# A change to a kernel

A Trainium2 kernel in raw Bass. Each change is traced through the code before it is run; then its result is given, and at the end why.

## The inputs

From the reference program:

~~~python
kernel_name = 'mk_vit_tower_d1_tok_img256_r4_34f72c'
~~~

The reference program's inputs, by name, type and shape:

~~~text
x: float32 [16, 1, 128, 512]
L0_tok_W: float32 [64, 64]
L0_tok_b: float32 [64]
L0_tok_pos_embed: float32 [1, 1024, 64]
L0_attn_Wk: float32 [64, 64]
L0_attn_bk: float32 [64]
L0_attn_Wq: float32 [64, 64]
L0_attn_bq: float32 [64]
L0_attn_Wv: float32 [64, 64]
L0_attn_bv: float32 [64]
L0_attn_Wr: float32 [64, 64]
L0_attn_br: float32 [64]
L0_ffn_gate_w: float32 [64, 16]
L0_ffn_gate_b: float32 [16]
L0_ffn_w1: float32 [16, 64, 128]
L0_ffn_w2: float32 [16, 64, 128]
L0_ffn_w3: float32 [16, 128, 64]
~~~

## The kernel

This version passes the check below. Parts that the changes do not touch are left out, as marked.

~~~python
from contextlib import ExitStack
import concourse.bass as bass
from concourse import mybir
F32 = mybir.dt.float32
F32R = mybir.dt.float32r
U32 = mybir.dt.uint32
ACT = mybir.ActivationFunctionType
ALU = mybir.AluOpType
AX_X = mybir.AxisListType.X
P = 128
IMAGES, MELS, FRAMES = 16, 128, 512
PATCH = 8
E = 64
MP, FP = MELS // PATCH, FRAMES // PATCH
TOKENS = MP * FP
ROWS = TOKENS // E
HEAD = 8
EXPERTS, HIDDEN = 16, 128
EPS = 1e-5
PAIRS = IMAGES // 2
BLOCKS = TOKENS // P
CHUNK = 512
TILES = CHUNK // P
CHUNKS = 2 * TOKENS // CHUNK
SLOTS = CHUNKS * EXPERTS
EPAIRS = EXPERTS // 2
SHIFTED = FRAMES - PATCH + 1
SILUS, HIDS, GATED = 4, 4, 4
EARLY = 2
EMBED, ADD1, ADD_BIAS = 0, (0, 1), (26, 27)
MEAN1, CENTER1, SQUARE1, VAR1, SCALE1 = (7, 9), (8, 9), (9, 11), (10, 12), (10, 11)
QKV = tuple(range(14, 22))
QKV_OUT = QKV
KPART, KTURN, KMAX, KSPREAD, KSUB = (19, 23), 26, 25, 27, (28, 29)
QMAX, QCENTER = (20, 25), (23, 24)
EXPS, KSUM, CONTEXT, CMASK, MIX, MSCALE = 31, 32, 33, 33, 35, 36
QSUM, QSCALE, QTURN = (33, 34), (33, 35), (38, 39)
ATTENDED, ADD2 = (40, 42), (40, 42)
MEAN2, CENTER2, SQUARE2, VAR2, SCALE2 = (41, 42), (41, 44), (42, 47), (45, 47), (46, 49)
ROUTE = {1: 0, 2: 16, 3: 33, 0: 51}
Z_TURN, Z_HI, Z_LO, LOGITS, LOGITS_OUT = 0, 0, 0, 3, 3
TOP, SHARES, GATES, GATES_TURN, GATES_OUT = 4, 5, 6, 8, 8
FOLD = {0: 5, 1: 5, 2: 7, 3: 12}
FINISH = {0: 5, 1: 5, 2: 7, 3: 11}
def vit_kernel(nc, x, tok_w, tok_b, pos, wk, bk, wq, bq, wv, bv, wr, br, gate_w, gate_b, w1, w2, w3, out):
    embed_dram = nc.dram_tensor("embed_scratch", (2, TOKENS, E), F32, kind="Internal").ap()
    gates_dram = nc.dram_tensor("gates_scratch", (2, EXPERTS, CHUNK), F32, kind="Internal").ap()
    with ExitStack() as ctx:
        def sb(name, shape, dt=F32):
            return ctx.enter_context(nc.sbuf_tensor(name, shape, dt))
        def bank(name):
            return ctx.enter_context(nc.psum_tensor(name, [P, 512], F32))
        def sem(name):
            return ctx.enter_context(nc.semaphore(name))
# ... lines 55 to 78 left out
        emb = sb("emb", [P, BLOCKS, 2, E])
        hx = sb("hx", [P, TOKENS])
        squares = sb("squares", [P, TOKENS])
        stats = [[sb(f"stats{n}_{k}", [P, 2 * BLOCKS]) for k in range(5)] for n in range(2)]
        qkv = sb("qkv", [P, BLOCKS, 3 * P])
        kpart = sb("kpart", [P, 2, P])
        kmax = sb("kmax", [P, 1])
        kdiag = sb("kdiag", [P, P])
        qmax = sb("qmax", [P, BLOCKS, 2 * E // HEAD])
        qsum = sb("qsum", [P, BLOCKS, 2 * E // HEAD])
        qinv = sb("qinv", [P, BLOCKS, 2 * E // HEAD])
        ksum = sb("ksum", [P, TILES, P])
        ctxT = sb("ctxT", [P, P])
        kinv = sb("kinv", [P, 1])
        mix = sb("mix", [P, P])
        qsT = sb("qsT", [P, TOKENS])
        h2 = sb("h2", [P, BLOCKS, 2, E])
        z = sb("z", [P, BLOCKS, 2, E])
        zs = [sb(f"zs{n}", [P, CHUNK], F32R) for n in range(CHUNKS)]
        residual = [sb(f"residual{n}", [P, TILES, E]) for n in range(CHUNKS)]
        logits_lo = sb("logits_lo", [P, TILES, EXPERTS])
        logits = sb("logits", [P, TILES, EXPERTS])
        top = sb("top", [P, TILES, 8])
        top_id = sb("top_id", [P, TILES, 8], U32)
        margin = sb("margin", [P, TILES])
        half_tanh = sb("half_tanh", [P, TILES])
        share = [sb(f"share{n}", [P, TILES]) for n in range(2)]
        hot = [sb(f"hot{n}", [P, TILES, EXPERTS]) for n in range(2)]
        weighted = [sb(f"weighted{n}", [P, TILES, EXPERTS]) for n in range(2)]
        gates = sb("gates", [P, TILES, EXPERTS])
        gatesT = sb("gatesT", [TILES * EXPERTS, P])
        gate_rows = [sb(f"gate_rows{n}", [P, EPAIRS, CHUNK]) for n in range(2)]
        silu = [sb(f"silu{n}", [P, CHUNK]) for n in range(SILUS)]
        hid = [sb(f"hid{n}", [P, CHUNK]) for n in range(HIDS)]
        gated = [sb(f"gated{n}", [P, CHUNK]) for n in range(GATED)]
        acc = [sb(f"acc{n}", [P, CHUNK]) for n in range(2)]
        result = [sb(f"result{n}", [P, TILES, E]) for n in range(2)]
        h1_ps = [bank(f"h1_ps{n}") for n in range(2)]
        h2_ps = [bank(f"h2_ps{n}") for n in range(2)]
        y_ps = bank("y_ps")
        tail_ps = bank("tail_ps")
        att_ps = [bank(f"att_ps{n}") for n in range(2)]
        passed = sem("passed")
        tok_w_loaded = sem("tok_w_loaded")
        embed_in = sem("embed_in")
        small_in = sem("small_in")
        experts_in = sem("experts_in")
        pool_const = sem("pool_const")
        setup_perm = sem("setup_perm")
        setup_turned = sem("setup_turned")
        setup_zero = sem("setup_zero")
        setup_done = sem("setup_done")
        positions_ready = sem("positions_ready")
        split_hi = sem("split_hi")
        experts_hi = sem("experts_hi")
        experts_ready = sem("experts_ready")
        rows_in = sem("rows_in")
        emb_ps_ready = sem("emb_ps_ready")
        emb_ready = sem("emb_ready")
        emb_stored = sem("emb_stored")
        hx_in = sem("hx_in")
        bias_added = sem("bias_added")
        sum_done = [sem(f"sum_done{n}") for n in range(2)]
        mean_ready = [sem(f"mean_ready{n}") for n in range(2)]
        centered = [sem(f"centered{n}") for n in range(2)]
        squared = [sem(f"squared{n}") for n in range(2)]
# ... lines 145 to 175 left out
        z_turned = sem("z_turned")
        z_hi = sem("z_hi")
        residual_kept = sem("residual_kept")
        z_split = sem("z_split")
        logits_ps_ready = sem("logits_ps_ready")
        logits_lo_ready = sem("logits_lo_ready")
        logits_ready = sem("logits_ready")
        top_ready = sem("top_ready")
        top_id_ready = sem("top_id_ready")
        margin_ready = sem("margin_ready")
        tanh_ready = sem("tanh_ready")
        shares_ready = sem("shares_ready")
        hot_ready = sem("hot_ready")
        weighted_ready = sem("weighted_ready")
        gates_ready = sem("gates_ready")
        gates_turned = sem("gates_turned")
        gatesT_ready = sem("gatesT_ready")
        gates_stored = sem("gates_stored")
        early_rows_in = [sem(f"early_rows_in{n}") for n in range(2)]
        gate_rows_in = [sem(f"gate_rows_in{n}") for n in range(2)]
        h1_done = sem("h1_done")
        h2_done = sem("h2_done")
        silu_done = sem("silu_done")
        hid_done = sem("hid_done")
        y_done = sem("y_done")
        gated_done = sem("gated_done")
        acc_done = sem("acc_done")
        folded = sem("folded")
        result_ready = sem("result_ready")
        result_out = [sem(f"result_out{n}") for n in range(2)]
        EMBED_DMAS = 1 + 1
        SMALL_DMAS = 8 + 1 + 6 + 2 + 1
        block = ctx.enter_context(nc.Block())
        def reuse(eng, last_use, count):
            if not isinstance(count, int) or count > 0:
                eng.wait_ge(last_use, count)
        def lone_wait(eng, signal, count):
            eng.wait_ge(signal, count)
            eng.sem_inc(passed, 1)
        def before(m, c):
            return (m, c - 1) if c else (m - 1, CHUNKS - 1)
        def projected(m, k):
            c, e = divmod(k, EXPERTS)
            if e % 2 == 0:
                return None
            if e >= 3:
                return m, c, (e - 3) // 2
            started = c > 0 or not isinstance(m, int) or m > 0
            return (*before(m, c), EPAIRS - 1) if started else None
        def place(c):
            t0 = c % (CHUNKS // 2) * TILES
            return c // (CHUNKS // 2), slice(t0, t0 + TILES)
        def split(m, c):
            return CHUNKS * m + (1, 3, 2, 4)[c]
        def uses(m, c):
            return CHUNKS // 2 * m + c // 2 + 1
        def for_slots(eng, attend, experts):
            for k in range(SLOTS):
                attend(0, k)
            for k in range(SLOTS):
                experts(0, k)
                attend(1, k)
            with eng.Fori(1, PAIRS - 1) as m:
                for k in range(SLOTS):
                    experts(m, k)
                    attend(m + 1, k)
            for k in range(SLOTS):
                experts(PAIRS - 1, k)
        def for_routes(m, k, route):
            for c in range(1, CHUNKS):
                if ROUTE[c] <= k < ROUTE[c] + EXPERTS:
                    route(m, c, k - ROUTE[c])
        @block.sync
        def _(sp):
            def load_rows(m):
                for b in range(2):
                    for i in range(PATCH):
                        row = x[2 * m + b, 0, i, :]
                        src = bass.AP(tensor=row.tensor, offset=row.offset,
                                      ap=[[1, PATCH], [PATCH * FRAMES, MP], [1, SHIFTED]])
                        p0 = b * E + i * PATCH
                        sp.dma_start(rows[p0:p0 + PATCH, :, 0:SHIFTED], src).then_inc(rows_in, 16)
            def spread_gates(m, c):
                n, ring = CHUNKS * m + c, c % 2
                lone_wait(sp, gatesT_ready, n + 1)
                sp.dma_start(gates_dram[ring].rearrange("e (t s) -> t e s", s=P),
                             gatesT[:, :]).then_inc(gates_stored, 16)
                lone_wait(sp, gates_stored, 16 * (n + 1))
                if not isinstance(n, int) or n > 1:
                    lone_wait(sp, gated_done, EPAIRS * (n - 1))
                for qs, rows_loaded in ((slice(0, EARLY), early_rows_in), (slice(EARLY, EPAIRS), gate_rows_in)):
                    for half in range(2):
                        src = gates_dram[ring].rearrange("(q a) t -> a q t", a=2)[half, qs]
                        sp.dma_start(gate_rows[ring][half * E:(half + 1) * E, qs, :],
                                     src.partition_broadcast(E)).then_inc(rows_loaded[ring], 16)
            def store(m, c):
                b, blocks = place(c)
                lone_wait(sp, result_ready, CHUNKS * m + c + 1)
                dst = out[2 * m + b, blocks.start * P:blocks.stop * P, :].rearrange("(t s) e -> s t e", s=P)
                sp.dma_start(dst, result[c % 2][:, :, :]).then_inc(result_out[c % 2], 16)
            def store_embedding(m):
                if not isinstance(m, int) or m > 0:
                    lone_wait(sp, attended, 2 * m)
                for u in range(2):
                    lone_wait(sp, emb_ready, 4 * m + 2 * u + 2)
                    for b in range(2):
                        dst = embed_dram[b, u * CHUNK:(u + 1) * CHUNK, :].rearrange("(t s) e -> s t e", s=P)
                        sp.dma_start(dst, emb[:, u * TILES:(u + 1) * TILES, b, :]).then_inc(emb_stored, 16)
            def load_channels(m):
                lone_wait(sp, emb_stored, 64 * (m + 1))
                for b in range(2):
                    sp.dma_start(hx[b * E:(b + 1) * E, :],
                                 embed_dram[b].rearrange("(c r) e -> c (r e)", r=ROWS)).then_inc(hx_in, 16)
            def pair(m, first, rows_left, pairs_left):
                if pairs_left:
                    store_embedding(m + 1)
                    load_channels(m + 1)
                if not first:
                    store(m - 1, 3)
                spread_gates(m, 1)
                if rows_left:
                    load_rows(m + 2)
                store(m, 0)
                spread_gates(m, 2)
                store(m, 1)
                spread_gates(m, 3)
                if pairs_left:
                    spread_gates(m + 1, 0)
                store(m, 2)
            def small(dst, src, loaded=small_in):
                sp.dma_start(dst, src).then_inc(loaded, 16)
            for d in range(2):
                small(tok_w_in[:, d, :], tok_w, tok_w_loaded)
            load_rows(0)
            small(emb_bias[:, :], tok_b.partition_broadcast(P), embed_in)
            small(pos_tok[:, :, :], pos[0].rearrange("(t s) e -> s t e", s=P), embed_in)
            for n, w in enumerate((wq, wk, wv, wr)):
                for d in range(2):
                    small(proj_in[:, n, d, :], w)
            store_embedding(0)
            for n, bias in enumerate((bq, bk, bv)):
                for d in range(2):
                    small(qkv_bias[:, n, d, :], bias.partition_broadcast(P))
            small(out_bias[:, :], br.partition_broadcast(P))
            load_channels(0)
            for d in range(2):
                small(gate_in[d * E:(d + 1) * E, :], gate_w)
            small(gate_bias[:, :], gate_b.partition_broadcast(P))
            for ring, w in enumerate((w1, w2)):
                for d in range(2):
                    raw = gate_rows[ring][d * E:(d + 1) * E, 0:4, :].rearrange("p a (b h) -> p (a b) h", h=HIDDEN)
                    sp.dma_start(raw, w.rearrange("e d h -> d e h")).then_inc(experts_in, 16)
            sp.dma_start(w3_sb[:, :, :], w3.rearrange("e h d -> h e d")).then_inc(experts_in, 16)
            load_rows(1)
            sp.wait_ge(experts_ready, 2)
            spread_gates(0, 0)
            pair(0, True, True, True)
            with sp.Fori(1, PAIRS - 2) as m:
                pair(m, False, True, True)
            pair(PAIRS - 2, False, False, True)
            pair(PAIRS - 1, False, False, False)
            store(PAIRS - 1, 3)
            for n in range(2):
                sp.wait_ge(result_out[n], 16 * PAIRS * CHUNKS // 2)
        @block.gpsimd
        def _(pool):
            gp = nc.gpsimd
            gp.memset(ident[:, :], 0.0).then_inc(pool_const, 1)
            gp.memset(fold[:, :], 0.0).then_inc(pool_const, 1)
            gp.memset(head_mask[:, :], 1.0).then_inc(pool_const, 1)
            gp.memset(ones[:, :], 1.0).then_inc(pool_const, 1)
            gp.memset(minus_half[:, :], -0.5).then_inc(pool_const, 1)
            gp.iota(expert_id[:, :], [[1, EXPERTS]], base=0, channel_multiplier=0,
                    allow_small_or_imprecise_dtypes=True).then_inc(pool_const, 1)
            pool.wait_ge(pool_const, 6)
            gp.affine_select(out=ident[:, :], in_=ident[:, :], compare_op=ALU.not_equal, fill=1.0,
                             base=0, pattern=[[-1, P]], channel_multiplier=1).then_inc(pool_const, 1)
            gp.affine_select(out=fold[:, :], in_=fold[:, :], compare_op=ALU.not_equal, fill=1.0,
                             base=0, pattern=[[-1, E]], channel_multiplier=1).then_inc(pool_const, 1)
            hm = head_mask[:, :].rearrange("p (g j) -> p g j", j=HEAD)
            gp.affine_select(out=hm, in_=hm, compare_op=ALU.is_ge, fill=0.0,
                             base=0, pattern=[[-HEAD, P // HEAD], [0, HEAD]], channel_multiplier=1).then_inc(pool_const, 1)
            pool.wait_ge(pool_const, 9)
            gp.affine_select(out=fold[:, :], in_=fold[:, :], compare_op=ALU.not_equal, fill=1.0,
                             base=-E, pattern=[[-1, E]], channel_multiplier=1).then_inc(pool_const, 1)
            gp.affine_select(out=hm, in_=hm, compare_op=ALU.is_ge, fill=0.0,
                             base=HEAD - 1, pattern=[[HEAD, P // HEAD], [0, HEAD]], channel_multiplier=-1).then_inc(pool_const, 1)
            hx_groups = hx[:, :].rearrange("p (g e) -> p g e", e=E)
            emb_groups = emb[:, :, :, :].rearrange("p t b e -> p (t b) e")
            h2_groups = h2[:, :, :, :].rearrange("p t b e -> p (t b) e")
            z_groups = z[:, :, :, :].rearrange("p t b e -> p (t b) e")
            q_heads = qkv[:, :, 0:P].rearrange("p t (g j) -> p t g j", j=HEAD)
            def norm_center(ln, m, u, dst, src):
                half = slice(u * BLOCKS, (u + 1) * BLOCKS)
                pool.wait_ge(mean_ready[ln], 2 * m + u + 1)
                mean = stats[ln][1][:, half].unsqueeze(2).broadcast_to([P, BLOCKS, E])
                gp.tensor_tensor(dst[:, half], src[:, half], mean, ALU.subtract).then_inc(centered[ln], 1)
            def norm_scale(ln, m, u, data):
                half = slice(u * BLOCKS, (u + 1) * BLOCKS)
                pool.wait_ge(var_ready[ln], 2 * m + u + 1)
                gp.tensor_tensor(stats[ln][4][:, half], stats[ln][3][:, half], minus_half[:, :],
                                 ALU.pow).then_inc(rstd_ready[ln], 1)
                pool.wait_ge(rstd_ready[ln], 2 * m + u + 1)
                rstd = stats[ln][4][:, half].unsqueeze(2).broadcast_to([P, BLOCKS, E])
                gp.tensor_tensor(data[:, half], data[:, half], rstd, ALU.mult).then_inc(normed[ln], 1)
            def attend(m, k):
                if k in CENTER1:
                    norm_center(0, m, CENTER1.index(k), hx_groups, hx_groups)
                if k in ADD_BIAS:
                    u = ADD_BIAS.index(k)
                    half = slice(u * BLOCKS, (u + 1) * BLOCKS)
                    if isinstance(m, int) and m == 0:
                        pool.wait_ge(small_in, 16 * SMALL_DMAS)
                    pool.wait_ge(emb_stored, 64 * (m + 1))
                    gp.tensor_tensor(emb_groups[:, half], emb_groups[:, half],
                                     out_bias[:, :].unsqueeze(1).broadcast_to([P, BLOCKS, E]), ALU.add).then_inc(bias_added, 1)
                if k in SCALE1:
                    norm_scale(0, m, SCALE1.index(k), hx_groups)
                if k in QKV_OUT and QKV_OUT.index(k) % 2 == 0:
                    t = QKV_OUT.index(k)
                    if isinstance(m, int) and m == 0 and t == 0:
                        pool.wait_ge(small_in, 16 * SMALL_DMAS)
                    pool.wait_ge(qkv_copied, BLOCKS // 2 * m + t // 2 + 1)
                    gp.tensor_tensor(qkv[:, t, :], qkv[:, t, :], qkv_bias[:, :, :, :].rearrange("p n d e -> p (n d e)"),
                                     ALU.add).then_inc(qkv_even, 1)
                for slots, signal, per_head, done in ((QCENTER, qmax_ready, qmax, q_shifted), (QSCALE, qinv_ready, qinv, q_ready)):
                    if k in slots:
                        u = slots.index(k)
                        half = slice(u * TILES, (u + 1) * TILES)
                        pool.wait_ge(signal, 2 * m + u + 1)
                        gp.tensor_tensor(q_heads[:, half], q_heads[:, half],
                                         per_head[:, half, :].unsqueeze(3).broadcast_to([P, TILES, P // HEAD, HEAD]),
                                         ALU.subtract if slots is QCENTER else ALU.mult).then_inc(done, 1)
                if k == KSUM:
                    pool.wait_ge(k_exp, m + 1)
                    reuse(pool, mix_ps_ready, m)
                    gp.tensor_tensor(ksum[:, :, :], qkv[:, 0:TILES, P:2 * P], qkv[:, TILES:BLOCKS, P:2 * P],
                                     ALU.add).then_inc(ksum_ready, 1)
                    pool.wait_ge(ksum_ready, 3 * m + 1)
                    gp.tensor_tensor(ksum[:, 0:2, :], ksum[:, 0:2, :], ksum[:, 2:4, :], ALU.add).then_inc(ksum_ready, 1)
                    pool.wait_ge(ksum_ready, 3 * m + 2)
                    gp.tensor_tensor(ksum[:, 0, :], ksum[:, 0, :], ksum[:, 1, :], ALU.add).then_inc(ksum_ready, 1)
                if k in CENTER2:
                    reuse(pool, z_turned, 2 * m)
                    norm_center(1, m, CENTER2.index(k), z_groups, h2_groups)
                if k in SCALE2:
                    norm_scale(1, m, SCALE2.index(k), z_groups)
            def accumulate(m, c, q):
                n = CHUNKS * m + c
                pool.wait_ge(gated_done, EPAIRS * n + q + 1)
                if q > 1:
                    pool.wait_ge(acc_done, (EPAIRS - 1) * n + q - 1)
                gp.tensor_tensor(acc[c % 2][:, :], acc[c % 2][:, :], gated[q % GATED][:, :],
                                 ALU.add).then_inc(acc_done, 1)
            def experts(m, k):
                at = projected(m, k)
                if at and at[2] > 0:
                    accumulate(*at)
            for_slots(pool, attend, experts)
            accumulate(PAIRS - 1, CHUNKS - 1, EPAIRS - 1)
        @block.scalar
        def _(act):
            sc = nc.scalar
            def route(m, c, step):
                n = CHUNKS * m + c
                b, blocks = place(c)
                if step == Z_HI:
                    if c < CHUNKS // 2:
                        act.wait_ge(z_turned, 2 * m + c + 1)
                        for i in range(2):
                            reuse(act, h2_done, EXPERTS * (n + 2 * i - CHUNKS + 1) if not isinstance(m, int) or m > 0 else 0)
                            img = slice(i * E, (i + 1) * E)
                            sc.activation(zs[c + 2 * i][img, :], tail_ps[img, :], ACT.Copy).then_inc(z_hi, 1)
                    reuse(act, result_ready, n - CHUNKS + 1)
                    sc.activation(residual[c][:, :, :], h2[:, blocks, b, :], ACT.Copy).then_inc(residual_kept, 1)
                if step == SHARES:
                    act.wait_ge(margin_ready, n + 1)
                    reuse(act, shares_ready, 2 * n)
                    sc.activation(half_tanh[:, :], margin[:, :], ACT.Tanh, scale=0.5).then_inc(tanh_ready, 1)
                if step == GATES_OUT:
                    act.wait_ge(gates_turned, n + 1)
                    reuse(act, gates_stored, 16 * n)
                    sc.activation(gatesT[:, :], tail_ps[0:TILES * EXPERTS, 0:P], ACT.Copy).then_inc(gatesT_ready, 1)
            def attend(m, k):
                if k in SQUARE1:
                    u = SQUARE1.index(k)
                    half = slice(u * CHUNK, (u + 1) * CHUNK)
                    act.wait_ge(centered[0], 2 * m + u + 1)
                    reuse(act, sq_sum_done[1], 2 * (m - 1) + u + 1 if not isinstance(m, int) or m > 0 else 0)
                    sc.activation(squares[:, half], hx[:, half], ACT.Square).then_inc(squared[0], 1)
                if k in QKV_OUT and QKV_OUT.index(k) % 2 == 0:
                    t = QKV_OUT.index(k)
                    act.wait_ge(qkv_ps_ready, BLOCKS * m + t + 1)
                    reuse(act, q_turned, 2 * m)
                    sc.activation(qkv[:, t, :], att_ps[0][:, 0:3 * P], ACT.Copy).then_inc(qkv_copied, 1)
                if k == EXPS:
# ... lines 472 to 475 left out
                if k in QTURN:
                    u = QTURN.index(k)
                    act.wait_ge(q_turned, 2 * m + u + 1)
                    reuse(act, attended, 2 * m)
                    sc.activation(qsT[:, u * CHUNK:(u + 1) * CHUNK], att_ps[u][:, :], ACT.Copy).then_inc(qsT_ready, 1)
                if k in SQUARE2:
# ... lines 482 to 488 left out
            def experts(m, k):
                g = SLOTS * m + k
                act.wait_ge(h1_done, g + 1)
                reuse(act, hid_done, g - SILUS + 1)
                sc.activation(silu[k % SILUS][:, :], h1_ps[k % 2][:, :], ACT.Silu).then_inc(silu_done, 1)
                for_routes(m, k, route)
            def attend_first(m, k):
                if isinstance(m, int) and m == 0 and k == KMAX:
                    act.wait_ge(experts_in, 16 * 5)
                    for raw, hi in zip(gate_rows, (w1_hi, w2_hi)):
                        sc.activation(hi[:, :, :], raw[:, 0:4, :].rearrange("p a (b h) -> p (a b) h", h=HIDDEN),
                                      ACT.Copy).then_inc(experts_hi, 1)
                attend(m, k)
            for_slots(act, attend_first, experts)
        @block.vector
        def _(dve):
# ... lines 505 to 519 left out
            ve.tensor_tensor(pos_tok[:, :, :], pos_tok[:, :, :],
                             emb_bias[:, :].unsqueeze(1).broadcast_to([P, BLOCKS, E]), ALU.add).then_inc(positions_ready, 1)
            def setup_rest():
                dve.wait_ge(small_in, 16 * SMALL_DMAS)
                ve.tensor_copy(gate_split[:, 0, :], gate_in[:, :]).then_inc(split_hi, 1)
                dve.wait_ge(split_hi, 1)
                ve.tensor_tensor(gate_split[:, 1, :], gate_in[:, :], gate_split[:, 0, :].bitcast(F32), ALU.subtract).then_inc(setup_done, 1)
                dve.wait_ge(setup_turned, 2)
                turned = tail_ps[:, 0:4 * E].rearrange("p (n e) -> p n e", n=4)
                for d in range(2):
                    ve.tensor_copy(proj[d * E:(d + 1) * E, :, d * E:(d + 1) * E],
                                   turned[d * E:(d + 1) * E]).then_inc(setup_done, 1)
            def split_low(n):
                hi, lo = ((w1_hi, w1_lo), (w2_hi, w2_lo))[n]
                dve.wait_ge(experts_in, 16 * 5)
                dve.wait_ge(experts_hi, n + 1)
                raw = gate_rows[n][:, 0:4, :].rearrange("p a (b h) -> p (a b) h", h=HIDDEN)
                ve.tensor_tensor(lo[:, :, :], raw, hi[:, :, :].bitcast(F32), ALU.subtract).then_inc(experts_ready, 1)
            def norm_sum(ln, m, u, data):
                half = slice(u * BLOCKS, (u + 1) * BLOCKS)
                ve.tensor_reduce(stats[ln][0][:, half], data[:, half], AX_X, ALU.add).then_inc(sum_done[ln], 1)
                dve.wait_ge(sum_done[ln], 2 * m + u + 1)
                ve.tensor_scalar(stats[ln][1][:, half], stats[ln][0][:, half], 1.0 / E, None, ALU.mult).then_inc(mean_ready[ln], 1)
            def norm_var(ln, m, u):
                half = slice(u * BLOCKS, (u + 1) * BLOCKS)
                dve.wait_ge(squared[ln], 2 * m + u + 1)
                ve.tensor_reduce(stats[ln][2][:, half], squares[:, u * CHUNK:(u + 1) * CHUNK].rearrange("p (g e) -> p g e", e=E),
                                 AX_X, ALU.add).then_inc(sq_sum_done[ln], 1)
                dve.wait_ge(sq_sum_done[ln], 2 * m + u + 1)
                ve.tensor_scalar(stats[ln][3][:, half], stats[ln][2][:, half], 1.0 / E, EPS,
                                 ALU.mult, ALU.add).then_inc(var_ready[ln], 1)
            def wait_qkv(m, u):
                dve.wait_ge(qkv_even, BLOCKS // 2 * m + TILES // 2 * (u + 1))
                dve.wait_ge(qkv_odd, BLOCKS // 2 * m + TILES // 2 * (u + 1))
            def attend(m, k):
                if k in ADD1:
                    u = ADD1.index(k)
                    dve.wait_ge(emb_ps_ready, 2 * m + u + 1)
                    reuse(dve, h2_ready, 4 * m)
                    if isinstance(m, int) and m == 0:
                        dve.wait_ge(positions_ready, 1)
                    half = slice(u * TILES, (u + 1) * TILES)
                    for b in range(2):
                        ve.tensor_tensor(emb[:, half, b, :],
                                         att_ps[u][:, :].rearrange("p (t b e) -> p t b e", t=TILES, b=2)[:, :, b, :],
                                         pos_tok[:, half, :], ALU.add).then_inc(emb_ready, 1)
                if k in MEAN1:
                    dve.wait_ge(hx_in, 32 * (m + 1))
                    norm_sum(0, m, MEAN1.index(k), hx_groups)
                if k in VAR1:
                    norm_var(0, m, VAR1.index(k))
                if k in QKV_OUT and QKV_OUT.index(k) % 2 == 1:
                    t = QKV_OUT.index(k)
                    dve.wait_ge(qkv_ps_ready, BLOCKS * m + t + 1)
                    reuse(dve, q_turned, 2 * m)
                    ve.tensor_tensor(qkv[:, t, :], att_ps[1][:, 0:3 * P], qkv_bias[:, :, :, :].rearrange("p n d e -> p (n d e)"),
                                     ALU.add).then_inc(qkv_odd, 1)
                if k in KPART:
                    u = KPART.index(k)
# ... lines 579 to 586 left out
                if k == KMAX:
                    dve.wait_ge(kpart_turned, m + 1)
                    ve.tensor_reduce(kmax[:, :], att_ps[0][:, 0:2 * P], AX_X, ALU.max).then_inc(kmax_ready, 1)
                    dve.wait_ge(kmax_ready, m + 1)
                    ve.tensor_scalar(kdiag[:, :], ident[:, :], kmax[:, 0:1], None, ALU.mult).then_inc(kdiag_ready, 1)
                if k in KSUB:
                    u = KSUB.index(k)
# ... lines 594 to 597 left out
                if k in QSUM:
                    u = QSUM.index(k)
                    half = slice(u * TILES, (u + 1) * TILES)
                    dve.wait_ge(q_exp, m + 1)
                    ve.tensor_reduce(qsum[:, half, :], q_heads[:, half], AX_X, ALU.add).then_inc(qsum_ready, 1)
                    dve.wait_ge(qsum_ready, 2 * m + u + 1)
                    ve.reciprocal(qinv[:, half, :], qsum[:, half, :]).then_inc(qinv_ready, 1)
# ... lines 605 to 607 left out
                if k == MSCALE:
                    dve.wait_ge(mix_ps_ready, m + 1)
                    ve.reciprocal(kinv[:, :], att_ps[1][:, P:P + 1]).then_inc(kinv_ready, 1)
                    dve.wait_ge(kinv_ready, m + 1)
                    ve.tensor_scalar(mix[:, :], att_ps[1][:, 0:P], kinv[:, 0:1], None, ALU.mult).then_inc(mix_ready, 1)
                if k in ADD2:
                    u = ADD2.index(k)
                    dve.wait_ge(attended, 2 * m + u + 1)
                    dve.wait_ge(bias_added, 2 * m + u + 1)
                    reuse(dve, residual_kept, CHUNKS * m)
                    half = slice(u * TILES, (u + 1) * TILES)
                    for b in range(2):
                        ve.tensor_tensor(h2[:, half, b, :],
                                         att_ps[u][:, :].rearrange("p (t b e) -> p t b e", t=TILES, b=2)[:, :, b, :],
                                         emb[:, half, b, :], ALU.add).then_inc(h2_ready, 1)
                if k in MEAN2:
                    dve.wait_ge(h2_ready, 4 * m + 2 * MEAN2.index(k) + 2)
# ... lines 625 to 629 left out
            def route(m, c, step):
                n = CHUNKS * m + c
                if step in (Z_LO, Z_LO + 1) and c < CHUNKS // 2:
                    i = step - Z_LO
                    img, other = slice(i * E, (i + 1) * E), slice((1 - i) * E, (2 - i) * E)
# ... lines 635 to 637 left out
                if step == LOGITS_OUT:
                    dve.wait_ge(logits_ps_ready, n + 1)
                    parts = tail_ps[:, 0:TILES * 2 * EXPERTS].rearrange("p (t h e) -> p t h e", h=2, e=EXPERTS)
                    ve.tensor_tensor(logits_lo[:, :, :], parts[:, :, 1, :],
                                     gate_bias[:, :].unsqueeze(1).broadcast_to([P, TILES, EXPERTS]),
                                     ALU.add).then_inc(logits_lo_ready, 1)
                    dve.wait_ge(logits_lo_ready, n + 1)
                    ve.tensor_tensor(logits[:, :, :], parts[:, :, 0, :], logits_lo[:, :, :], ALU.add).then_inc(logits_ready, 1)
                if step == TOP:
                    lone_wait(dve, logits_ready, n + 1)
                    for j in range(TILES):
                        ve.max(top[:, j, :], logits[:, j, :]).then_inc(top_ready, 1)
                    dve.wait_ge(top_ready, TILES * (n + 1))
                    reuse(dve, tanh_ready, n)
                    ve.tensor_tensor(margin[:, :], top[:, :, 0], top[:, :, 1], ALU.subtract).then_inc(margin_ready, 1)
                    for j in range(TILES):
                        ve.max_index(top_id[:, j, :], top[:, j, :], logits[:, j, :]).then_inc(top_id_ready, 1)
                if step == SHARES:
# ... lines 656 to 660 left out
                    dve.wait_ge(tanh_ready, n + 1)
                    for r in range(2):
                        ve.tensor_scalar(share[r][:, :], half_tanh[:, :], 0.5 - r, 0.5, ALU.mult, ALU.add).then_inc(shares_ready, 1)
                if step == GATES:
                    dve.wait_ge(hot_ready, 2 * (n + 1))
                    dve.wait_ge(shares_ready, 2 * (n + 1))
                    for r in range(2):
                        ve.tensor_tensor(weighted[r][:, :, :], hot[r][:, :, :],
                                         share[r][:, :].unsqueeze(2).broadcast_to([P, TILES, EXPERTS]),
                                         ALU.mult).then_inc(weighted_ready, 1)
                    dve.wait_ge(weighted_ready, 2 * (n + 1))
                    reuse(dve, gates_turned, n)
                    ve.tensor_tensor(gates[:, :, :], weighted[0][:, :, :], weighted[1][:, :, :],
                                     ALU.add).then_inc(gates_ready, 1)
            def weigh(m, c, q):
                n = CHUNKS * m + c
                others = EPAIRS - 1
                dve.wait_ge(y_done, EPAIRS * n + q + 1)
                if q in (0, EARLY):
                    dve.wait_ge((gate_rows_in if q else early_rows_in)[c % 2], 32 * uses(m, c))
                if q == 0:
                    reuse(dve, folded, n - 1)
                    dst = acc[c % 2]
                else:
                    reuse(dve, acc_done, others * n + q - GATED if q > GATED else others * (n - 1) + min(q + GATED, q % GATED + 4))
                    dst = gated[q % GATED]
                ve.tensor_tensor(dst[:, :], y_ps[:, :], gate_rows[c % 2][:, q, :], ALU.mult).then_inc(gated_done, 1)
            def finish(m, c):
                dve.wait_ge(folded, CHUNKS * m + c + 1)
                reuse(dve, result_out[c % 2], 16 * (uses(m, c) - 1))
                ve.tensor_tensor(result[c % 2][:, :, :], tail_ps[:, 0:TILES * E].rearrange("p (t e) -> p t e", e=E),
                                 residual[c][:, :, :], ALU.add).then_inc(result_ready, 1)
            def experts(m, k):
                c, e = divmod(k, EXPERTS)
                g = SLOTS * m + k
                started = c > 0 or not isinstance(m, int) or m > 0
                dve.wait_ge(silu_done, g + 1)
                dve.wait_ge(h2_done, g + 1)
                reuse(dve, y_done, SLOTS // 2 * m + (k - HIDS) // 2 + 1)
                ve.tensor_tensor(hid[k % HIDS][:, :], silu[k % SILUS][:, :], h2_ps[k % 2][:, :], ALU.mult).then_inc(hid_done, 1)
                if at := projected(m, k):
                    weigh(*at)
                if e == FINISH[c] and started:
                    finish(*before(m, c))
                for_routes(m, k, route)
            def attend_first(m, k):
                attend(m, k)
                if isinstance(m, int) and m == 0 and k == VAR1[0]:
                    setup_rest()
                if isinstance(m, int) and m == 0 and k in (KSUB[1], QTURN[1]):
                    split_low((KSUB[1], QTURN[1]).index(k))
            for_slots(dve, attend_first, experts)
            weigh(PAIRS - 1, CHUNKS - 1, EPAIRS - 1)
            finish(PAIRS - 1, CHUNKS - 1)
        @block.tensor
        def _(pe):
            te = nc.tensor
            samples = rows[:, :, :].rearrange("p m f -> p (m f)")
            pe.wait_ge(pool_const, 11)
# ... lines 720 to 722 left out
            def setup_rest():
                pe.wait_ge(small_in, 16 * SMALL_DMAS)
                for n in range(4):
                    mm = te.transpose(tail_ps[:, n * E:(n + 1) * E], proj_in[:, n, :, :].rearrange("o d c -> o (d c)"),
                                      ident[0:E, 0:E])
                mm.then_inc(setup_turned, 1)
                pe.wait_ge(setup_done, 5)
            def attend(m, k):
                if k == EMBED:
                    reuse(pe, h2_ready, 4 * m)
                    lone_wait(pe, rows_in, 16 * 2 * PATCH * (m + 1))
                    for t in range(BLOCKS):
                        cols = samples[:, PATCH * P * t:PATCH * (P * (t + 1) - 1) + 1:PATCH]
# ... lines 736 to 784 left out
            def route(m, c, step):
                n = CHUNKS * m + c
                b, blocks = place(c)
                if step == Z_TURN and c < CHUNKS // 2:
                    if not isinstance(n, int) or n > 0:
                        pe.wait_ge(gatesT_ready, n)
                    if c == 1:
                        reuse(pe, result_ready, n - 2)
                    pe.wait_ge(normed[1], 2 * m + c + 1)
                    for j in range(TILES):
                        mm = te.transpose(tail_ps[:, j * P:(j + 1) * P], z[:, blocks.start + j, :, :].rearrange("p b e -> p (b e)"),
                                          ident[:, :])
                    mm.then_inc(z_turned, 1)
# ... lines 798 to 805 left out
                if step == GATES_TURN:
                    if c > 0:
                        reuse(pe, result_ready, n - 1)
                    lone_wait(pe, gates_ready, n + 1)
                    te.transpose(tail_ps[0:TILES * EXPERTS, 0:P], gates[:, :, :].rearrange("p t e -> p (t e)"),
                                 ident[:, :]).then_inc(gates_turned, 1)
            def project(m, c, q):
                n = CHUNKS * m + c
                pe.wait_ge(hid_done, EXPERTS * n + 2 * q + 2)
                reuse(pe, gated_done, EPAIRS * n + q)
                for a in range(2):
                    e = 2 * q + a
                    mm = te.matmul(y_ps[a * E:(a + 1) * E, :], w3_sb[:, e, :], hid[e % HIDS][:, :], start=True, stop=True)
                mm.then_inc(y_done, 1)
            def fold_sum(m, c, reader, count):
                pe.wait_ge(acc_done, (EPAIRS - 1) * (CHUNKS * m + c + 1))
                pe.wait_ge(reader, count)
                for j in range(TILES):
                    mm = te.matmul(tail_ps[:, j * E:(j + 1) * E], acc[c % 2][:, j * P:(j + 1) * P], fold[:, :],
                                   start=True, stop=True)
                mm.then_inc(folded, 1)
            def experts(m, k):
                c, e = divmod(k, EXPERTS)
                n, g = CHUNKS * m + c, SLOTS * m + k
                started = c > 0 or not isinstance(m, int) or m > 0
                if e == 0:
                    pe.wait_ge(z_split, split(m, c))
                    if isinstance(m, int) and m == 0 and c == 0:
                        pe.wait_ge(experts_ready, 2)
                        pe.wait_ge(experts_in, 16 * 5)
                for hi, lo, banks, reader, done in ((w1_hi, w1_lo, h1_ps, silu_done, h1_done),
                                                    (w2_hi, w2_lo, h2_ps, hid_done, h2_done)):
                    reuse(pe, reader, g - 1)
                    te.matmul(banks[k % 2][:, :], hi[:, e, :], zs[c][:, :], start=True, stop=False)
                    te.matmul(banks[k % 2][:, :], lo[:, e, :], zs[c][:, :], start=False, stop=True).then_inc(done, 1)
                if at := projected(m, k):
                    project(*at)
                if e == FOLD[c] and started:
                    if c < CHUNKS - 1:
                        fold_sum(*before(m, c), logits_ready, n + 2)
                    else:
                        fold_sum(*before(m, c), gatesT_ready, n + 1 if isinstance(m, int) and m == PAIRS - 1 else n + 2)
                for_routes(m, k, route)
            def attend_first(m, k):
                if isinstance(m, int) and m == 0 and k == QKV[0]:
                    setup_rest()
                attend(m, k)
            for_slots(pe, attend_first, experts)
            project(PAIRS - 1, CHUNKS - 1, EPAIRS - 1)
            fold_sum(PAIRS - 1, CHUNKS - 1, result_ready, CHUNKS * PAIRS - 1)
_INS = ["x", "L0_tok_W", "L0_tok_b", "L0_tok_pos_embed", "L0_attn_Wk", "L0_attn_bk", "L0_attn_Wq", "L0_attn_bq",
        "L0_attn_Wv", "L0_attn_bv", "L0_attn_Wr", "L0_attn_br", "L0_ffn_gate_w", "L0_ffn_gate_b",
        "L0_ffn_w1", "L0_ffn_w2", "L0_ffn_w3"]
def kernel(**inputs):
# ... lines 860 to 864 left out
    for name in _INS:
        a = np.ascontiguousarray(inputs[name])
        arrays[f"in_{name}"] = a
        args.append(nc.dram_tensor(f"in_{name}", a.shape, mybir.dt.from_np(a.dtype), kind="ExternalInput").ap())
    out = nc.dram_tensor("out_0", (IMAGES, TOKENS, E), F32, kind="ExternalOutput").ap()
# ... lines 870 to 873 left out
~~~

## The check

Each version is built for the chip and then run in the instruction-level simulator with its race detector on. The run must end, and the outputs must be finite and agree with the reference within bounds. A version can fail by a data race, a semaphore race, a deadlock, NaN or inf, wrong values, a read of memory that it has not written, or a refusal by the build. The simulator fills memory that was never written with NaN and refuses most reads of bytes that still belong to an earlier tile. The race detector takes semaphore waits and drains, with what follows from them, as order. Queue order serves between TensorE's matmuls and transposes, except in the row-tile case below; on another engine it does not order a compute instruction's write after an earlier compute instruction's read, whatever the distance. It also counts as data races, when nothing orders them, two engines on one PSUM bank and 32-partition quadrant, reads included; two matmuls from different row tiles of one tiling mode into one bank and quadrant; and two Pool instructions in which different Q7 cores both read or both write the same 16 partitions, the cores being counted from each operand's start partition. A wait on an engine's compute instruction covers its earlier compute instructions. Most reads of SBUF or PSUM bytes last written under another tensor's name are refused, padding included.

## Change 1, to the kernel above

~~~diff
--- before.py
+++ after.py
@@ -112,6 +112,7 @@
         hid = [sb(f"hid{n}", [P, CHUNK]) for n in range(HIDS)]
         gated = [sb(f"gated{n}", [P, CHUNK]) for n in range(GATED)]
         acc = [sb(f"acc{n}", [P, CHUNK]) for n in range(2)]
+        row_ids = sb("row_ids", [P, CHUNKS * TILES], U32)
         result = [sb(f"result{n}", [P, TILES, E]) for n in range(2)]
         h1_ps = [bank(f"h1_ps{n}") for n in range(2)]
         h2_ps = [bank(f"h2_ps{n}") for n in range(2)]
@@ -202,6 +203,8 @@
         acc_done = sem("acc_done")
         folded = sem("folded")
         result_ready = sem("result_ready")
+        rows_named = sem("rows_named")
+        rows_taken = sem("rows_taken")
         result_out = [sem(f"result_out{n}") for n in range(2)]
         EMBED_DMAS = 1 + 1
         SMALL_DMAS = 8 + 1 + 6 + 2 + 1
@@ -268,11 +271,6 @@
                         src = gates_dram[ring].rearrange("(q a) t -> a q t", a=2)[half, qs]
                         sp.dma_start(gate_rows[ring][half * E:(half + 1) * E, qs, :],
                                      src.partition_broadcast(E)).then_inc(rows_loaded[ring], 16)
-            def store(m, c):
-                b, blocks = place(c)
-                lone_wait(sp, result_ready, CHUNKS * m + c + 1)
-                dst = out[2 * m + b, blocks.start * P:blocks.stop * P, :].rearrange("(t s) e -> s t e", s=P)
-                sp.dma_start(dst, result[c % 2][:, :, :]).then_inc(result_out[c % 2], 16)
             def store_embedding(m):
                 if not isinstance(m, int) or m > 0:
                     lone_wait(sp, attended, 2 * m)
@@ -290,18 +288,13 @@
                 if pairs_left:
                     store_embedding(m + 1)
                     load_channels(m + 1)
-                if not first:
-                    store(m - 1, 3)
                 spread_gates(m, 1)
                 if rows_left:
                     load_rows(m + 2)
-                store(m, 0)
                 spread_gates(m, 2)
-                store(m, 1)
                 spread_gates(m, 3)
                 if pairs_left:
                     spread_gates(m + 1, 0)
-                store(m, 2)
             def small(dst, src, loaded=small_in):
                 sp.dma_start(dst, src).then_inc(loaded, 16)
             for d in range(2):
@@ -334,9 +327,6 @@
                 pair(m, False, True, True)
             pair(PAIRS - 2, False, False, True)
             pair(PAIRS - 1, False, False, False)
-            store(PAIRS - 1, 3)
-            for n in range(2):
-                sp.wait_ge(result_out[n], 16 * PAIRS * CHUNKS // 2)
         @block.gpsimd
         def _(pool):
             gp = nc.gpsimd
@@ -427,12 +417,32 @@
                     pool.wait_ge(acc_done, (EPAIRS - 1) * n + q - 1)
                 gp.tensor_tensor(acc[c % 2][:, :], acc[c % 2][:, :], gated[q % GATED][:, :],
                                  ALU.add).then_inc(acc_done, 1)
+            def store(m, c):
+                n = CHUNKS * m + c
+                lone_wait(pool, result_ready, n + 1)
+                for j in range(TILES):
+                    t = c * TILES + j
+                    gp.indirect_dma_start(out.rearrange("i n e -> (i n) e"),
+                                          bass.IndirectOffsetOnAxis(ap=row_ids[:, t:t + 1], axis=0),
+                                          result[c % 2][:, j, :], None, engine_sem=rows_taken).then_inc(result_out[c % 2], 16)
+                if c == CHUNKS - 1:
+                    lone_wait(pool, rows_taken, CHUNKS * TILES * (m + 1))
+                    gp.tensor_scalar(row_ids[:, :], row_ids[:, :], 2.0 * TOKENS, None, ALU.add).then_inc(rows_named, 1)
+                    lone_wait(pool, rows_named, m + 2)
             def experts(m, k):
+                c, e = divmod(k, EXPERTS)
                 at = projected(m, k)
                 if at and at[2] > 0:
                     accumulate(*at)
+                if e == FINISH[c] and (c > 0 or not isinstance(m, int) or m > 0):
+                    store(*before(m, c))
+            gp.iota(row_ids[:, :], [[P, CHUNKS * TILES]], base=0, channel_multiplier=1).then_inc(rows_named, 1)
+            pool.wait_ge(rows_named, 1)
             for_slots(pool, attend, experts)
             accumulate(PAIRS - 1, CHUNKS - 1, EPAIRS - 1)
+            store(PAIRS - 1, CHUNKS - 1)
+            for n in range(2):
+                pool.wait_ge(result_out[n], 16 * TILES * PAIRS * CHUNKS // 2)
         @block.scalar
         def _(act):
             sc = nc.scalar
@@ -687,7 +697,7 @@
                 ve.tensor_tensor(dst[:, :], y_ps[:, :], gate_rows[c % 2][:, q, :], ALU.mult).then_inc(gated_done, 1)
             def finish(m, c):
                 dve.wait_ge(folded, CHUNKS * m + c + 1)
-                reuse(dve, result_out[c % 2], 16 * (uses(m, c) - 1))
+                reuse(dve, result_out[c % 2], 16 * TILES * (uses(m, c) - 1))
                 ve.tensor_tensor(result[c % 2][:, :, :], tail_ps[:, 0:TILES * E].rearrange("p (t e) -> p t e", e=E),
                                  residual[c][:, :, :], ALU.add).then_inc(result_ready, 1)
             def experts(m, k):
~~~

### Trace

1. Diff in order.
 - Adds `row_ids`, `[P, 16]` U32, 64 bytes per partition.
 - Adds semaphores `rows_named` and `rows_taken`.
 - Removes `store` from sync, along with its calls in `pair`, the tail `store(PAIRS - 1, 3)` and the final `result_out` waits.
 - Adds `store` to Pool: four indirect scatters from `result[c % 2]` into `out`, offsets from `row_ids`, and an update of `row_ids` after chunk 3.
 - Pool `experts` calls `store(*before(m, c))` at `e == FINISH[c]`. An iota fills `row_ids` before `for_slots`; the last store and waits follow it.
 - `finish` now waits for `16 * TILES * (uses(m, c) - 1)`.

2. Are the row numbers right? The iota gives `row_ids[p, t] = 128*t + p`, and `t = c*4 + j`.
 - The old store used `place(c)`: image c//2, first block (c%2)*4. For c=1, j=0 that is image 0, row 512+p; the new value is 128*4+p = 512+p.
 - For c=2, j=0 it is image 1, row 0, flat row 1024+p; the new value is 128*8+p.
 - For c=3, j=3 it is 1024+7*128+p = 1920+p; the new value is 15*128+p.
 - Each pair adds 2.0*1024 = 2048. Pair 7 peaks at 7*2048+2047 = 16383, the last of 16*1024 rows. The update after it gives at most 18431, which no scatter uses.
 - The add goes through fp32, exact below 2^24. Rows within one scatter are distinct, as the Trainium skill (DMA page) requires for indirect scatters.

3. Who writes `row_ids` before the first read? The iota raises `rows_named` to 1 and `pool.wait_ge(rows_named, 1)` follows it.
 - For the update, 16 scatters per pair each carry `engine_sem=rows_taken`. After (0,3) the wait is 16*1 = 16, and after (7,3) it is 128. All of those scatters are issued before the wait, and none beyond them, so only the full set meets it.
 - The update raises `rows_named` to m+2: 2 after pair 0, 9 after pair 7. The next scatter sits behind that wait.
 - This closes the overwrite provided `engine_sem` marks the offsets as taken, which is what its use here says.

4. Is `result` safe?
 - Scatter reads come after `lone_wait(pool, result_ready, n + 1)`, the increment on the DVE write.
 - DVE rewrites after `result_out[c % 2]`. Each chunk adds 4*16 = 64. At (0,0) and (0,1), uses=1 and the count is 0. At (0,2), uses=2 and the wait is 64, all four scatters of chunk 0. At (3,1), uses=7 and the wait is 384, six earlier chunks of that ring. At (7,3), uses=16 and the wait is 960.
 - Can a later scatter fill the count early? The scatters of the current chunk need the `result_ready` that this same `finish` raises, so no. Sharing one semaphore among four DMAs is sound, because only the total is waited for. The final wait is 16*4*8*4//2 = 1024 per ring, matching 16 chunks of 64.

5. Do the scatters race in `out`? The four of one chunk are not ordered with each other, and neighbouring chunks may overlap in flight. From step 2, every (m, c, j) names its own 128 rows, so no byte is written twice. By the addresses actually touched there is no conflict. A detector that charged the whole `out` view to each scatter would object; nothing printed says that it does.

6. Can Pool now deadlock? Take c=0, k=5, m≥1.
 - Pool first does `accumulate` q=1, then waits for `result_ready` of the previous chunk.
 - DVE at slot 5 does `weigh` q=1 before `finish`. PE at slot 5 does `project` q=1 before `fold_sum`.
 - `fold_sum` waits for `acc_done` 7*(previous n + 1). Pool gave the last of those at e=1.
 - Its other wait, `logits_ready` n+2, is from chunk 1's route at k=3. None of these needs Pool beyond slot 5.

7. The tight case is c=3: `FINISH` 11, `FOLD` 12.
 - Pool at k=59 does q=4, then waits. DVE at k=59 issues hid and `weigh` q=4, then waits for `folded`.
 - PE must reach k=60. Its matmuls there need `silu_done` and `hid_done` up to g-1, hid through slot 58, already issued. Slot 60 is even, so `projected` is None.
 - `gatesT_ready` n+2 comes from ACT at k=59 (51+8), after `gates_turned` at PE k=59 and `gates_ready` at DVE k=57.
 - Pool attend slots all end by 46-49, so none is held back. In pair 7 the count is n+1, chunk 3's own gates, done at k=41.
 - No cycle forms.

8. Middle cases.
 - c=1 at k=21: the fold needs logits of chunk 2 at k=19.
 - c=2 at k=39: the fold needs logits of chunk 3 at k=36. PE attends issued before it include `QTURN` 38, fed by Pool `QSCALE` at 33, earlier in Pool order.
 - Pool `ADD_BIAS` at 26 and 27 waits for sync, which no longer waits for results. PE and DVE attend bodies are partly left out; the printed slot numbers show no need of a later Pool slot.
 - The tail runs `accumulate` then `store`: `fold_sum` waits for `result_ready` 31, from `finish(7,2)` at e=11.

9. Did a removed sync wait order something else?
 - `load_rows(m+2)` overwrites `rows` read for pair m+1. `store_embedding(m+1)` still waits for `emb_ready` 4(m+1)+4, after PE's embedding.
 - `gates_dram[ring]` for chunk n is rewritten after `gatesT_ready` n+1. DVE makes those gates during chunk n-1, after it waited at q=0 and q=2 of chunk n-2 for both row loads.
 - `gate_rows` keeps its `gated_done` 8*(n-1) wait.
 - `hx` is reloaded behind `emb_ready`, which follows `h2_ready` of the earlier pair. Nothing leaned on `result_ready` in sync.

10. Legality. Indirect DMA is issued from GpSimd, SBUF to HBM, as the Trainium skill (DMA page) assigns it. Source `[128, 64]` has contiguous 256-byte rows, with one U32 offset per partition and no cast. Pool iota and `tensor_scalar` touch SBUF only. Growth is 64 bytes.

11. No fault was found. The riskiest access is the in-place update of `row_ids` behind outstanding scatters, closed by `lone_wait(pool, rows_taken, CHUNKS * TILES * (m + 1))`; next is how the detector views the unordered scatters into `out`, disjoint by address. The forecast is a pass.

Verdict before the run: it passes the check (chance of passing: 75 in 100).

### Result

The version failed with a data race.

~~~text
RaceCondition: Single-core race (core 0)
WRITE(row_ids) without proper synchronization with prior op READ(row_ids) that updates result_out0 to 80, but this WRITE only waited on result_out0 >= 64.
Prior Instruction I-721 :  PL DMACopy out=[dt.float32@out_0_set:[[64, 16384], [1, 64]]] in=[dt.float32@result0_set:[[256, 128], [1, 64]], dt.uint32@row_ids_set+8:[[16, 128], [1, 1]], R[Pool_last_index_719]] queue=qPoolDynamic mode=Copy oob_is_err=True cce_op=AluOpType.bypass single_packet=False ant_dge_precooked=False  update:S[result_out0]+=16 update:S[rows_taken]++1
Current Instruction I-787 :  PL TensorScalarPtr out=[dt.uint32@row_ids_set:[[16, 128], [1, 16]]] in=[dt.uint32@row_ids_set:[[16, 128], [1, 16]], 2048] op0=AluOpType.add reverse0=False op1=AluOpType.bypass reverse1=False apply_transpose=False is_tensor_scalar_addr=False is_scalar_tensor_tensor=False is_tensor_tensor_scan=False negate_second_output=False  update:S[rows_named]++1
~~~

## Trying a fix

The later operation is the in-place add of 2048 to `row_ids` after `store(0, 3)`; the earlier one is a scatter that reads `row_ids_set+8` from `result0`. Column 8 is c=2, j=0: chunk 0 brings `result_out0` to 64, and this scatter brings it to 80. The 64 is inherited: `finish(0, 2)` waited for it before raising `result_ready`, for which Pool waited. The change's `lone_wait(pool, rows_taken, ...)` does not cure this: the detector ties the DMA's offset read to completion on `result_out`, and the `engine_sem` count is not that proof. Step 3 assumed it was. The update must follow all 16 scatters, and a completion wait on both rings gives that. At c=3, `uses(m, c)` is 2m+2 and each ring has 64*(2m+2). A wait directly before the update covers every pair; `result` already has such a wait in `finish`.

~~~diff
--- before.py
+++ after.py
@@ -428,4 +428,6 @@
                 if c == CHUNKS - 1:
                     lone_wait(pool, rows_taken, CHUNKS * TILES * (m + 1))
+                    for ring in range(2):
+                        lone_wait(pool, result_out[ring], 16 * TILES * uses(m, c))
                     gp.tensor_scalar(row_ids[:, :], row_ids[:, :], 2.0 * TOKENS, None, ALU.add).then_inc(rows_named, 1)
                     lone_wait(pool, rows_named, m + 2)
~~~

Pair 0 now waits for 128 on each ring, and pair 7 for 1024, exactly the scatters issued by then. Later scatters follow the waits on Pool, so they cannot fill the count, and completion of issued DMAs needs no further compute slot, so no cycle is added. The remaining risks are the register-held counts inside the loop and a hidden race; the scatters into `out` before this update drew no report. A pass is likely. Chance of passing: 86 in 100.

The patched version passed the check.

The run confirms that waiting for both rings' completion removes the race; it was not run on a chip. The patch cures the fault as the check defines it. It gives up Pool's overlap with the tail of each pair's scatters. The kept `rows_taken` wait becomes redundant. With the update moved into the next pair's `store(m + 1, 0)`, a direct wait on ring 1 would do, since `finish` already covers ring 0.

## Why change 1 failed

The rule that decides the case comes from the message: a scatter's read of its offsets ends, for the checker, with the DMA's completion semaphore, and the count from `engine_sem` does not order a write after it. Before the change there was no offset tile to overwrite; sync's plain stores read only `result`, which `finish` guards by completion.

Whether a chip would suffer is unclear. The Trainium skill (DMA page) has Q7 cores compute the descriptors before the SDMA engines move data; nothing run here shows whether the offsets have been read when `engine_sem` rises.

The trace in hindsight. Step 3 went wrong. It found the right pair and the right counts, then closed it "provided `engine_sem` marks the offsets as taken, which is what its use here says". That took the change's own intent as proof. The printed scatter has two signals, `engine_sem=rows_taken` and `.then_inc(result_out[c % 2], 16)`, and only the second reports the DMA's completion. Tracing what the update had reached on that one gives 64 per ring in pair 0, against 128 issued. Step 11 then named this access the riskiest and closed it with the same unproved line.

Step 5's worry about unordered scatters into `out` is settled for the checker: the message prints the target as `[[64, 16384], [1, 64]]`, and the patched version, which adds its waits only at the end of each pair, leaves the scatters within a pair just as unordered. The other counts (384, 960, 1024, the fold waits) recount correctly.

To carry over. When a change rewrites the offset tile of indirect DMAs still outstanding, check that the rewrite waits for the DMAs' full completion count, counting each ring up to the last scatter; an issue-side semaphore such as `engine_sem` did not count as the end of the offset read here.
